# An accumulating indirect DMA ahead of the row gathers in the combine phase's GpSimd program

A Trainium2 kernel in raw Bass, reviewed for correctness before it was run.

## The reference

~~~python
import numpy as np
import jax
import jax.numpy as jnp
def _softmax(x, axis=-1):
    return jax.nn.softmax(x, axis=axis)
def _gelu(x):
    return jax.nn.gelu(x, approximate=True)
def _silu(x):
    return jax.nn.silu(x)
def _sigmoid(x):
    return jax.nn.sigmoid(x)
def _layernorm(x, axis=-1, eps=1e-05):
    m = jnp.mean(x, axis=axis, keepdims=True)
    v = jnp.var(x, axis=axis, keepdims=True)
    return (x - m) / jnp.sqrt(v + eps)
def _scatter_add(tgt, idx, src, axis=0):
    return tgt.at[idx].add(src)
def _segment_sum(src, seg, n):
    return jax.ops.segment_sum(src, seg, n)
kernel_name = 'mk_seq_postln_d1_jaxref_r4_9d5e8f'
def setup_inputs(seed: int=0):
    np.random.seed(seed)
    _w = jnp.asarray
    def _L0_attn_setup():
        import jax, jax.numpy as jnp
        import numpy as np
        B, S, HID = (1, 1024, 512)
        NH, D = (16, 128)
        RATIO, TOPK, WIN = (4, 8, 128)
        ROPE_DIM = D // 2
        EPS = 1e-06
        NEG = -1e+30
        def rmsnorm(x, w):
            return x * jax.lax.rsqrt(jnp.mean(x * x, axis=-1, keepdims=True) + EPS) * w
        def apply_rope(x, pos):
            half = ROPE_DIM // 2
            inv = 1.0 / 10000.0 ** (jnp.arange(half, dtype=x.dtype) * (2.0 / ROPE_DIM))
            ang = pos.astype(x.dtype)[:, None] * inv[None, :]
            cos, sin = (jnp.cos(ang), jnp.sin(ang))
            x1, x2, rest = (x[..., :half], x[..., half:ROPE_DIM], x[..., ROPE_DIM:])
            return jnp.concatenate([x1 * cos - x2 * sin, x1 * sin + x2 * cos, rest], axis=-1)
        key = jax.random.key(seed)
        ks = jax.random.split(key, 16)
        n = jax.random.normal
        s = 0.02
        return {'hidden_states': n(ks[0], (B, S, HID), jnp.float32), 'Wq': n(ks[1], (HID, NH * D)) * s, 'bq': jnp.zeros((NH * D,)), 'Wcmp': n(ks[2], (HID, 1)) * s, 'bcmp': jnp.zeros((1,)), 'Wk': n(ks[3], (HID, D)) * s, 'bk': jnp.zeros((D,)), 'Wv': n(ks[4], (HID, D)) * s, 'bv': jnp.zeros((D,)), 'Wlk': n(ks[5], (HID, NH * D)) * s, 'blk': jnp.zeros((NH * D,)), 'Wlv': n(ks[6], (HID, NH * D)) * s, 'blv': jnp.zeros((NH * D,)), 'qn_w': jnp.ones((D,)), 'kn_w': jnp.ones((D,)), 'Wo': n(ks[7], (NH * D, HID)) * s, 'bo': jnp.zeros((HID,))}
    _L0_attn_in = _L0_attn_setup()
    def _L0_ffn_setup():
        import jax, jax.numpy as jnp
        import numpy as np
        DIM = 512
        INTER = 352
        E = 16
        TOPK = 4
        G = 4
        TOPK_G = 2
        N_SHARED = 2
        ROUTE_SCALE = 1.0
        INIT_STD = 0.02
        B, S = (1, 512)
        key = jax.random.key(seed)
        ks = jax.random.split(key, 9)
        std = INIT_STD
        x = jax.random.normal(ks[0], (B, S, DIM), jnp.float32)
        gate_w = jax.random.normal(ks[1], (E, DIM), jnp.float32) * std
        expert_bias = jnp.zeros((E,), jnp.float32)
        w1 = jax.random.normal(ks[2], (E, DIM, INTER), jnp.float32) * std
        w3 = jax.random.normal(ks[3], (E, DIM, INTER), jnp.float32) * std
        w2 = jax.random.normal(ks[4], (E, INTER, DIM), jnp.float32) * std
        sh = N_SHARED * INTER
        sw1 = jax.random.normal(ks[5], (DIM, sh), jnp.float32) * std
        sw3 = jax.random.normal(ks[6], (DIM, sh), jnp.float32) * std
        sw2 = jax.random.normal(ks[7], (sh, DIM), jnp.float32) * std
        return {'x': x, 'gate_w': gate_w, 'expert_bias': expert_bias, 'w1': w1, 'w2': w2, 'w3': w3, 'sw1': sw1, 'sw2': sw2, 'sw3': sw3}
    _L0_ffn_in = _L0_ffn_setup()
    _d = {'L0_attn_hidden_states': _L0_attn_in['hidden_states'], 'L0_attn_Wq': _L0_attn_in['Wq'], 'L0_attn_bq': _L0_attn_in['bq'], 'L0_attn_Wcmp': _L0_attn_in['Wcmp'], 'L0_attn_bcmp': _L0_attn_in['bcmp'], 'L0_attn_Wk': _L0_attn_in['Wk'], 'L0_attn_bk': _L0_attn_in['bk'], 'L0_attn_Wv': _L0_attn_in['Wv'], 'L0_attn_bv': _L0_attn_in['bv'], 'L0_attn_Wlk': _L0_attn_in['Wlk'], 'L0_attn_blk': _L0_attn_in['blk'], 'L0_attn_Wlv': _L0_attn_in['Wlv'], 'L0_attn_blv': _L0_attn_in['blv'], 'L0_attn_qn_w': _L0_attn_in['qn_w'], 'L0_attn_kn_w': _L0_attn_in['kn_w'], 'L0_attn_Wo': _L0_attn_in['Wo'], 'L0_attn_bo': _L0_attn_in['bo'], 'L0_ffn_gate_w': _L0_ffn_in['gate_w'], 'L0_ffn_expert_bias': _L0_ffn_in['expert_bias'], 'L0_ffn_w1': _L0_ffn_in['w1'], 'L0_ffn_w2': _L0_ffn_in['w2'], 'L0_ffn_w3': _L0_ffn_in['w3'], 'L0_ffn_sw1': _L0_ffn_in['sw1'], 'L0_ffn_sw2': _L0_ffn_in['sw2'], 'L0_ffn_sw3': _L0_ffn_in['sw3']}
    _x0 = _d['L0_attn_hidden_states']
    _d['L0_attn_hidden_states'] = jax.random.normal(jax.random.fold_in(jax.random.key(seed), 1), (1, 2048, 512), dtype=_x0.dtype)
    del _x0
    return _d
def reference(L0_attn_hidden_states, L0_attn_Wq, L0_attn_bq, L0_attn_Wcmp, L0_attn_bcmp, L0_attn_Wk, L0_attn_bk, L0_attn_Wv, L0_attn_bv, L0_attn_Wlk, L0_attn_blk, L0_attn_Wlv, L0_attn_blv, L0_attn_qn_w, L0_attn_kn_w, L0_attn_Wo, L0_attn_bo, L0_ffn_gate_w, L0_ffn_expert_bias, L0_ffn_w1, L0_ffn_w2, L0_ffn_w3, L0_ffn_sw1, L0_ffn_sw2, L0_ffn_sw3):
    def _L0_attn_ref(hidden_states, Wq, bq, Wcmp, bcmp, Wk, bk, Wv, bv, Wlk, blk, Wlv, blv, qn_w, kn_w, Wo, bo):
        import jax, jax.numpy as jnp
        import numpy as np
        B, S, HID = (1, 1024, 512)
        NH, D = (16, 128)
        RATIO, TOPK, WIN = (4, 8, 128)
        ROPE_DIM = D // 2
        EPS = 1e-06
        NEG = -1e+30
        def rmsnorm(x, w):
            return x * jax.lax.rsqrt(jnp.mean(x * x, axis=-1, keepdims=True) + EPS) * w
        def apply_rope(x, pos):
            half = ROPE_DIM // 2
            inv = 1.0 / 10000.0 ** (jnp.arange(half, dtype=x.dtype) * (2.0 / ROPE_DIM))
            ang = pos.astype(x.dtype)[:, None] * inv[None, :]
            cos, sin = (jnp.cos(ang), jnp.sin(ang))
            x1, x2, rest = (x[..., :half], x[..., half:ROPE_DIM], x[..., ROPE_DIM:])
            return jnp.concatenate([x1 * cos - x2 * sin, x1 * sin + x2 * cos, rest], axis=-1)
        Bq, Sq, _ = hidden_states.shape
        C = Sq // RATIO
        scale = 1.0 / jnp.sqrt(jnp.float32(D))
        pos = jnp.arange(Sq)
        q = (hidden_states @ Wq + bq).reshape(Bq, Sq, NH, D).transpose(0, 2, 1, 3)
        q = apply_rope(rmsnorm(q, qn_w), pos)
        w_log = (hidden_states @ Wcmp + bcmp).reshape(Bq, C, RATIO)
        w_cmp = jax.nn.softmax(w_log, axis=-1)
        entries = jnp.einsum('bcr,bcrh->bch', w_cmp, hidden_states.reshape(Bq, C, RATIO, HID))
        block_ends = jnp.arange(1, C + 1) * RATIO - 1
        ck = apply_rope(rmsnorm(entries @ Wk + bk, kn_w), block_ends)
        cv = entries @ Wv + bv
        sc = jnp.einsum('bhsd,bcd->bhsc', q, ck) * scale
        causal = block_ends[None, None, None, :] <= pos[None, None, :, None]
        sc = jnp.where(causal, sc, NEG)
        tv, ti = jax.lax.top_k(sc, TOPK)
        sel = (tv > NEG / 2).astype(sc.dtype)
        m = jnp.max(tv, axis=-1, keepdims=True)
        e = jnp.exp(tv - m) * sel
        pw = e / jnp.maximum(e.sum(axis=-1, keepdims=True), 1e-09)
        v_g = cv[jnp.arange(Bq)[:, None, None, None], ti]
        ctx_sparse = jnp.einsum('bhsk,bhskd->bhsd', pw, v_g)
        lk = apply_rope(rmsnorm((hidden_states @ Wlk + blk).reshape(Bq, Sq, NH, D).transpose(0, 2, 1, 3), kn_w), pos)
        lv = (hidden_states @ Wlv + blv).reshape(Bq, Sq, NH, D).transpose(0, 2, 1, 3)
        nc = Sq // WIN
        qc = q.reshape(Bq, NH, nc, WIN, D)
        def windowize(x):
            prev = jnp.pad(x, ((0, 0), (0, 0), (WIN, 0), (0, 0)))[:, :, :-WIN].reshape(Bq, NH, nc, WIN, D)
            cur = x.reshape(Bq, NH, nc, WIN, D)
            return jnp.concatenate([prev, cur], axis=3)
        kw, vw = (windowize(lk), windowize(lv))
        i = jnp.arange(WIN)[:, None]
        j = jnp.arange(2 * WIN)[None, :]
        rel = i + WIN - j
        band = (rel >= 0) & (rel <= WIN)
        kpos_ok = jnp.arange(nc)[:, None, None] * WIN - WIN + j[None] >= 0
        mask = band[None] & kpos_ok
        sl = jnp.einsum('bhcqd,bhckd->bhcqk', qc, kw) * scale
        sl = jnp.where(mask[None, None], sl, NEG)
        pl = jax.nn.softmax(sl, axis=-1)
        ctx_local = jnp.einsum('bhcqk,bhckd->bhcqd', pl, vw).reshape(Bq, NH, Sq, D)
        merged = (ctx_sparse + ctx_local) * 0.5
        out = merged.transpose(0, 2, 1, 3).reshape(Bq, Sq, NH * D) @ Wo + bo
        return out
    def _L0_ffn_ref(x, gate_w, expert_bias, w1, w2, w3, sw1, sw2, sw3):
        import jax, jax.numpy as jnp
        import numpy as np
        DIM = 512
        INTER = 352
        E = 16
        TOPK = 4
        G = 4
        TOPK_G = 2
        N_SHARED = 2
        ROUTE_SCALE = 1.0
        INIT_STD = 0.02
        B, S = (1, 512)
        b, s, d = x.shape
        T = b * s
        xf = x.reshape(T, d)
        scores = jax.nn.sigmoid(xf @ gate_w.T)
        original_scores = scores
        scores = scores + expert_bias
        sg = scores.reshape(T, G, E // G)
        group_scores = sg.max(axis=-1)
        _, gidx = jax.lax.top_k(group_scores, TOPK_G)
        gmask = jnp.zeros((T, G), bool).at[jnp.arange(T)[:, None], gidx].set(True)
        masked = jnp.where(gmask[:, :, None], sg, -jnp.inf).reshape(T, E)
        _, idx = jax.lax.top_k(masked, TOPK)
        w = jnp.take_along_axis(original_scores, idx, axis=1)
        w = w / jnp.sum(w, axis=-1, keepdims=True)
        w = w * ROUTE_SCALE
        cw = jnp.zeros((T, E), x.dtype).at[jnp.arange(T)[:, None], idx].add(w)
        h = jax.nn.silu(jnp.einsum('td,edh->teh', xf, w1)) * jnp.einsum('td,edh->teh', xf, w3)
        y = jnp.einsum('teh,ehd,te->td', h, w2, cw)
        z = jax.nn.silu(xf @ sw1) * (xf @ sw3) @ sw2
        return (y + z).reshape(b, s, d)
    x = L0_attn_hidden_states
    x = _layernorm(x + _L0_attn_ref(x, L0_attn_Wq, L0_attn_bq, L0_attn_Wcmp, L0_attn_bcmp, L0_attn_Wk, L0_attn_bk, L0_attn_Wv, L0_attn_bv, L0_attn_Wlk, L0_attn_blk, L0_attn_Wlv, L0_attn_blv, L0_attn_qn_w, L0_attn_kn_w, L0_attn_Wo, L0_attn_bo), axis=-1)
    x = _layernorm(x + _L0_ffn_ref(x, L0_ffn_gate_w, L0_ffn_expert_bias, L0_ffn_w1, L0_ffn_w2, L0_ffn_w3, L0_ffn_sw1, L0_ffn_sw2, L0_ffn_sw3), axis=-1)
    return x
_drawn_inputs = setup_inputs
def setup_inputs(seed=0):
    import zlib
    import numpy as np
    out = dict(_drawn_inputs(seed))
    spreads = {'L0_attn_bq': (0.0, 0.372),
     'L0_attn_bk': (0.0, 0.375),
     'L0_attn_bv': (0.0, 0.1),
     'L0_attn_blk': (0.0, 0.8),
     'L0_attn_blv': (0.0, 0.1),
     'L0_attn_qn_w': (1.0, 0.6),
     'L0_attn_kn_w': (1.0, 0.6),
     'L0_attn_bo': (0.0, 0.1),
     'L0_ffn_expert_bias': (0.0, 0.416)}
    factors = {'L0_ffn_gate_w': 3.775, 'L0_ffn_w1': 2.803, 'L0_ffn_w2': 2.745, 'L0_ffn_w3': 2.745}
    for name, (base, spread) in spreads.items():
        noise = np.random.default_rng([zlib.crc32(name.encode()), seed]).standard_normal(out[name].shape)
        drawn = base * np.exp(spread * noise) if base else spread * noise
        out[name] = jnp.asarray(drawn.astype(out[name].dtype))
    for name, factor in factors.items():
        out[name] = (out[name] * factor).astype(out[name].dtype)
    return out
~~~

## The kernel before

This version passed the check below.

Parts that the change does not touch are left out, as marked.

~~~python
from contextlib import ExitStack
import numpy as np
import concourse.bass as bass
from concourse import mybir
F32 = mybir.dt.float32
F32R = mybir.dt.float32r
BF16 = mybir.dt.bfloat16
I32 = mybir.dt.int32
U32 = mybir.dt.uint32
ALU = mybir.AluOpType
ACT = mybir.ActivationFunctionType
AX = mybir.AxisListType
P = 128
S = 2048
HID = 512
KC = HID // P
NH = 16
D = 128
NT = S // P
RATIO = 4
C = S // RATIO
CB = C // P
EPT = P // RATIO
TOPK = 8
ROT = D // 4
CH = 512
NCH = S // CH
TPC = CH // P
EPS = 1e-6
LN_EPS = 1e-5
NEG = -1e30
FLOOR = -1e29
TAKEN = 3e38
INTER = 352
HB = 3
E = 16
NSH = 2
EG = 4
G = E // EG
PICK = 4
PICK_G = 2
MAXT = PICK * NT + E + 2
EARLY = NCH - 1
RING = 4
QUARTERS = 4
WCOLS = 2 * KC * INTER + HB * HID
HEAD_COLS = 3 * KC * D + 2 + D
# ... lines 48 to 53 left out
def build(nc, t):
    ctx = ExitStack()
    with ctx:
        def sb(name, shape, dt=F32, stack=ctx):
            return stack.enter_context(nc.sbuf_tensor(name, shape, dt))
        def sem(name, stack=ctx):
            return stack.enter_context(nc.semaphore(name))
        bank = [ctx.enter_context(nc.psum_tensor(f"bank{i}", [P, CH], F32)) for i in range(8)]
        acc = sb("acc", [P, NT, HID])
        ident = sb("ident", [P, P])
        xs = nc.dram_tensor("slots_in", [MAXT * P, HID], F32, kind="Internal").ap()
        ys = nc.dram_tensor("slots_out", [MAXT * P, HID], F32, kind="Internal").ap()
        zero_sem = sem("slots_zeroed")
        zero_count = 16 * (MAXT // 2 + (MAXT - PICK * NT) // 2)
        norm1 = (sb("ln1_mv", [P, NT, 2]), sb("ln1_rstd", [P, NT]), sb("ln1_bias", [P, NT]), sb("ln1_stats", [P, 4, 6]))
        att = ExitStack()
        with att:
            attention(nc, t, bank, acc, ident, norm1, (xs, ys), zero_sem, zero_count,
                      lambda n, s, d=F32: sb(n, s, d, att), lambda n: sem(n, att), sb)
        feed_forward(nc, t, bank, acc, ident, xs, ys, [(zero_sem, zero_count)],
                     sb, sem)
def attention(nc, t, bank, acc, ident, norm1, slots_dram, zero_sem, zero_count, sb, sem, sb_for):
# ... lines 76 to 90 left out
    bias_rows = nc.dram_tensor("bias_rows", [NH, 2 * D], F32, kind="Internal").ap()
# ... lines 92 to 96 left out
    with s1:
        compress(nc, t, bank, xhi, xlo, acc, ident, rope, band, diag, ck_hi, ck_lo, cv, bqk, blv, bo, wraw, whi, wlo,
                 bias_rows, (w_in, b_in, blv_in, w_high, w_low, bo_in), lambda n, s, d=F32: sb_for(n, s, d, s1),
                 lambda n: once.append(nc.alloc_semaphore(name=n)) or once[-1])
# ... lines 101 to 104 left out
def compress(nc, t, bank, xhi, xlo, acc, ident, rope, band, diag, ck_hi, ck_lo, cv, bqk, blv, bo, wraw, whi, wlo,
# ... lines 106 to 152 left out
    with nc.Block() as block:
# ... lines 154 to 286 left out
        def _(pool):
# ... lines 288 to 296 left out
            pool.wait_ge(tab_in, 32)
            pool.tensor_scalar(cos_end[0:2 * ROT, :], cos_sin[0:2 * ROT, ends], norm_w[0:2 * ROT, 0:1], None,
                               ALU.mult).then_inc(ends_done, 1)
            for half_ in range(2):
                pool.wait_ge(sin_in, 16 * (half_ + 1))
                pool.tensor_scalar(sin_end[:, half_ * (C // 2):(half_ + 1) * (C // 2)], sin[:, RATIO - 1:S // 2:RATIO],
                                   norm_w[0:2 * ROT, 2:3], None, ALU.mult).then_inc(ends_done, 1)
            for k in range(KC):
                pool.wait_ge(w_high, k + 1)
# ... lines 306 to 311 left out
        def _(dve):
# ... lines 313 to 320 left out
            dve.wait_ge(logits, NT)
            dve.tensor_scalar(logit[:, :], logit[:, :], bcmp[:, 0:1], None, ALU.add).then_inc(wstep, 1)
            dve.wait_ge(wturn, 1)
            dve.tensor_copy(by_tile[:, :], b_soft[0:NT, 0:P]).then_inc(wstep, 1)
# ... lines 325 to 390 left out
def heads(nc, t, bank, xhi, xlo, acc, ident, norm1, slots_dram, zero_sem, zero_count, rope, band, diag, qk_hi, qk_lo, cv,
          bqk, blv, bo, wraw, whi, wlo, bias_rows, head_sems, used_sems, sb, sem):
    w_in, b_in, blv_in, w_high, w_low, bo_in = head_sems
    KEEP = 4
    VKEEP = 8
    STEPS = 2 * NT
    W_AT = (1, 3, 5, 7)
    whi = [whi[0], sb("whi1", [P, KC, 3 * D], F32R)]
    wlo = [wlo[0], sb("wlo1", [P, KC, 3 * D], F32R)]
    WO_AT = 9
# ... lines 401 to 424 left out
    b_qkT = b_local[:, 2 * P:4 * P]
    xs, ys = slots_dram
    s_zero, s_const = sem("zeros_made"), sem("constants_made")
    wo_in = sem("wo_in")
# ... lines 429 to 446 left out
    class At:
        def __init__(self, i, j, first, last):
# ... lines 449 to 457 left out
            self.final = last and 0 <= j < STEPS and j // NT == 1
    def steps(i, first=False, last=False):
        for j in range(-2 if first else 0, STEPS + (8 if last else 0)):
            yield lambda off, j=j: At(i, j + off, first, last)
# ... lines 462 to 545 left out
    def dve_select(dve, a):
# ... lines 547 to 562 left out
        if tile == 0:
            dve.tensor_scalar(lifted[:, :], two, FLOOR, -1.0, ALU.max, ALU.mult).then_inc(s_lift, 1)
            dve.wait_ge(s_lift, a.head * 2 + 1)
            dve.wait_ge(s_rstd, n + 1)
            dve.tensor_scalar(nbias[:, a.slot, :], lifted[:, :], rstd[:, a.slot, 0:1], None, ALU.mult).then_inc(s_bias, 1)
        else:
            dve.tensor_scalar(nbias[:, a.slot, :], two, -1.0, rstd[:, a.slot, 0:1], ALU.mult, ALU.mult).then_inc(s_bias, 1)
# ... lines 570 to 580 left out
    def dve_keep(dve, a):
# ... lines 582 to 588 left out
        if a.tile == 0:
            dve.tensor_scalar(total[:, a.slot, :], total[:, a.slot, :], 1e-9, None, ALU.max).then_inc(s_lift, 1)
            dve.wait_ge(s_lift, a.head * 2 + 2)
        dve.reciprocal(share[:, a.slot, :], total[:, a.slot, :]).then_inc(s_share, 1)
# ... lines 593 to 614 left out
    def dve_ln_eps(dve, a):
        dve.wait_ge(s_lnmv, a.tile + 1)
        dve.tensor_scalar(ln_rstd[:, a.tile:a.tile + 1], ln_mv[:, a.tile, 1:2], LN_EPS, None, ALU.add).then_inc(s_lneps, 1)
    def dve_ln_bias(dve, a):
        dve.wait_ge(s_lnr, a.tile + 1)
# ... lines 620 to 732 left out
    NP = NH // 2
    with nc.Block() as block:
        @block.sync
        def _(sp):
            def head_of(h):
                return t["wh"][bass.ds(h, 1), :, :].rearrange("o p c -> (o p) c")
            def load_w(h):
                sp.wait_ge(w_low, h * KC)
                sp.dma_start(wraw[:, :, :, :].rearrange("p a k d -> p (a k d)"), head_of(h)[:, 0:3 * KC * D]).then_inc(w_in, 16)
            def load_wo(h):
                wait_for(sp, s_wol, h)
                sp.dma_start(wo[:, :], t["Wo"][bass.ds(h * D, D), :]).then_inc(wo_in, 16)
            def load_bias(h, par):
                sp.wait_ge(s_nat, h * NT - NT)
                sp.dma_start(bqk[:, par, :], bias_rows[bass.ds(h, 1), :].broadcast_to([P, 2 * D])).then_inc(b_in[par], 16)
                sp.wait_ge(s_ctxl, h * NT - NT)
                sp.dma_start(blv[:, par:par + 1], head_of(h)[0:1, 3 * KC * D + 2:HEAD_COLS].rearrange("o d -> d o")).then_inc(blv_in[par], 16)
# ... lines 750 to 755 left out
            sp.wait_ge(s_zero, 1)
            for n in range(MAXT // 4):
                zero(n, xs)
            for h in (2, 3):
                load_w(h)
                load_wo(h)
                load_bias(h, h % 2)
            for n in range(MAXT // 4, MAXT // 2):
                zero(n, xs)
            for n in range(PICK * NT // 2, MAXT // 2):
                zero(n, ys)
            with sp.Fori(2, NP) as i:
                for par in range(2):
# ... lines 769 to 788 left out
        def _(pool):
# ... lines 790 to 794 left out
            for i in range(NP):
                pool_pair(pool, i, first=i == 0, last=i == NP - 1)
def feed_forward(nc, t, bank, acc, ident, xs, ys, zeroed, sb_in, sem_in):
    whole = ExitStack()
    def sb(name, shape, dt=F32, stack=whole):
# ... lines 800 to 802 left out
    with whole:
        slots = sb("slots", [P, NT, PICK], U32)
        pick_w = sb("pick_w", [P, NT, PICK])
        tile_expert = sb("tile_expert", [P, MAXT], I32)
        first_tile = sb("first_tile", [P, E + 1], I32)
        mv = sb("mv", [P, NT, 2])
# ... lines 809 to 813 left out
        ring_lo = sb("ring_lo", [P, RING, WCOLS], F32R)
        staged = sb("staged0", [P, WCOLS])
        s_piece = [sem(f"piece_in{j}") for j in range(QUARTERS)]
        x_in = sem("xslot_in")
        front(nc, t, bank, acc, ident, xs, zeroed, slots, pick_w, tile_expert, first_tile, neghalf, x, x_in,
              ring_hi, ring_lo, staged, s_piece, sb, sem)
        routed(nc, t, bank, ident, xs, ys, tile_expert, first_tile, x, x_in, ring_hi, ring_lo, staged, s_piece, sb, sem)
        combine(nc, t, bank, acc, ident, ys, slots, pick_w, mv, rstd, neghalf, stats, ring_hi, ring_lo, staged, sb, sem)
def quarter(q):
    return slice(q * WCOLS // QUARTERS, (q + 1) * WCOLS // QUARTERS)
def three_products(pe, out, hi_lo_w, hi_lo_x, first, last):
    (wh_, wl_), (xh_, xl_) = hi_lo_w, hi_lo_x
    pe.matmul(out, wl_, xh_, start=first, stop=False)
    pe.matmul(out, wh_, xl_, start=False, stop=False)
    return pe.matmul(out, wh_, xh_, start=False, stop=last)
def w13_cols(w, k):
    at = (w * KC + k) * INTER
# ... lines 831 to 834 left out
def front(nc, t, bank, acc, ident, xs, zeroed, slots, pick_w, tile_expert, first_tile, neghalf, x, x_in,
          whi, wlo, staged, s_piece, sb, sem):
    NB = NSH * HB
    POOL_BLOCKS = 4
    RAWS = 3
    PAD = 8
    PIECES = 3 * QUARTERS
    st = ExitStack()
    with st:
# ... lines 844 to 850 left out
        logitT = work[0:E, 0:CH]
        byt = work[:, 0:MAXT * E // 2].bitcast(BF16).rearrange("p (t e) -> p t e", e=E)
        gateT = sb("gateT", [P, KC, E], F32, st)
        ebias = sb("ebias", [P, E], F32, st)
# ... lines 855 to 860 left out
        trib = sb("trib", [P, 2, P], BF16, st)
        ramp = sb("ramp", [P, MAXT], F32, st)
        tiles = [sb(f"tiles{i}", [P, PAD + E], F32, st) for i in range(2)]
        upto = sb("upto", [P, E], F32, st)
        load = sb("load", [P, E], F32, st)
        texp = sb("texp", [P, MAXT], F32, st)
        slot4 = sb("slot4", [P, NT, PICK], F32, st)
        csum = sb("csum", [P, NT], F32, st)
# ... lines 869 to 916 left out
        with nc.Block() as block:
            @block.sync
            def _(sp):
                def load_piece(i):
# ... lines 921 to 923 left out
                    q = i % QUARTERS
                    sp.dma_start(staged[:, quarter(q)], t["wexp"][e, :, quarter(q)]).then_inc(s_piece[q], 16)
                sp.dma_start(gateT[:, :, :], t["gateT"].rearrange("(k p) e -> p k e", p=P)).then_inc(g_in, 16)
                for i in range(QUARTERS):
                    load_piece(i)
                sp.dma_start(ebias[:, :], t["ebias"].broadcast_to([P, E])).then_inc(w_in, 16)
                sp.dma_start(tri, t["tri"]).then_inc(w_in, 16)
                sp.dma_start(ramp[:, :], t["ramp"].broadcast_to([P, MAXT])).then_inc(w_in, 16)
                for i in range(QUARTERS, PIECES + QUARTERS):
                    load_piece(i)
# ... lines 934 to 937 left out
            def _(pe):
# ... lines 939 to 1006 left out
                def counts():
                    pe.wait_ge(s_pick, 1)
                    picks = pickedb[:, :, :].rearrange("p n e -> p (n e)")
                    pe.matmul(b_count, trib[:, 0, :], picks, start=True, stop=False)
                    for m in range(1, NT):
                        pe.matmul(b_count[:, m * E:NT * E], trib[:, 1, :], picks[:, 0:(NT - m) * E], start=False,
                                  stop=(m == NT - 1))
                    for m in range(NT):
# ... lines 1015 to 1045 left out
            def _(act):
# ... lines 1047 to 1050 left out
                def piece_high(i):
                    s, cols = piece(i)
                    act.wait_ge(s_piece[i % QUARTERS], 16 * (i // QUARTERS + 1))
                    act.copy(whi[:, s, cols], staged[:, cols]).then_inc(s_whi, 1)
                def x_high(c, k):
                    act.wait_ge(s_xt, c * KC + k + 1)
# ... lines 1057 to 1100 left out
            def _(pool):
                def piece_low(i):
                    s, cols = piece(i)
                    pool.wait_ge(s_whi, i + 1)
                    pool.tensor_tensor(wlo[:, s, cols], staged[:, cols], whi[:, s, cols].bitcast(F32),
                                       ALU.subtract).then_inc(s_wlo, 1)
                pool.memset(neghalf[:, :], -0.5)
# ... lines 1108 to 1118 left out
                for n in range(NT):
                    for k in range(PICK):
                        pool.indirect_dma_start(xs[:, :], bass.IndirectOffsetOnAxis(ap=slots[:, n, k:k + 1], axis=0),
                                                acc[:, n, :], None, bounds_check=MAXT * P - 1,
                                                oob_is_err=False).then_inc(s_scat[n // TPC], 16)
                    if n % 2:
                        pool.wait_ge(s_scat[n // TPC], 16 * PICK * (n % TPC + 1))
# ... lines 1126 to 1128 left out
            def _(dve):
# ... lines 1130 to 1151 left out
                for x_ in (*runs, *tiles):
                    zeroed_ = x_[:, :, :] if len(x_.shape) == 3 else x_[:, :]
                    then(dve.memset(zeroed_, 0.0))
                then(dve.tensor_scalar(texp[:, 0:E], ramp[:, 0:E], float(P), None, ALU.mult))
                for c in range(NCH):
                    dve.wait_ge(s_gl, (c + 1) * KC)
# ... lines 1158 to 1167 left out
                for o in range(G):
# ... lines 1169 to 1173 left out
                    if o:
                        then(dve.tensor_tensor(cmp[:, :, 0:o], other.to_broadcast([P, NT, o]), gbest[:, :, 0:o], ALU.is_gt))
                        then(dve.tensor_tensor(grank[:, :, 0:o], grank[:, :, 0:o], cmp[:, :, 0:o], ALU.add))
                then(dve.tensor_scalar(grank[:, :, :], grank[:, :, :], float(PICK_G), None, ALU.is_lt))
                gm = grank[:, :, :].unsqueeze(3).to_broadcast([P, NT, G, EG])
                c4 = choice[:, :, :].rearrange("p n (g e) -> p n g e", e=EG)
# ... lines 1180 to 1205 left out
                then(dve.tensor_reduce(load[:, :], by16[:, :, :], AX.X, ALU.add))
                then(dve.tensor_scalar(flat_run(tiles[0], 0), load[:, :], 1.0, None, ALU.max))
                then(dve.tensor_scalar(load[:, :], load[:, :], 1.0, None, ALU.max))
                total = flat_run(running(tiles[0], [tiles[1], tiles[0]], flat_run), 0)
                then(dve.scalar_tensor_tensor(upto[:, :], total, 1.0, load[:, :], ALU.add, ALU.subtract))
                then(dve.tensor_scalar(load[:, :], upto[:, :], float(P), None, ALU.mult))
                then(dve.tensor_tensor(slotf[:, :, :], within, load[:, :].unsqueeze(1).to_broadcast([P, NT, E]), ALU.add))
                dve.nop().then_inc(s_count, 1)
                halves = (choice, cmp)
                for k in range(PICK):
                    then(dve.scalar_tensor_tensor(halves[k % 2][:, :, :], place, float(k + 1), slotf[:, :, :],
                                                  ALU.is_equal, ALU.mult))
                    then(dve.tensor_reduce(slot4[:, :, k:k + 1], halves[k % 2][:, :, :], AX.X, ALU.add))
                dve.tensor_copy(slots[:, :, :], slot4[:, :, :]).then_inc(s_slots, 1)
                def shares():
                    then(dve.tensor_tensor(sig[:, :, :], sig[:, :, :], picked, ALU.mult))
# ... lines 1222 to 1230 left out
                def first_tiles():
                    then(dve.tensor_scalar(load[:, :], total, 1.0, None, ALU.add))
                    then(dve.tensor_copy(first_tile[:, E:E + 1], load[:, E - 1:E]))
                    then(dve.tensor_copy(first_tile[:, 0:E], upto[:, :]))
                    then(dve.tensor_tensor(byt[:, :, :], ramp[:, :].unsqueeze(2).to_broadcast([P, MAXT, E]),
                                           upto[:, :].unsqueeze(1).to_broadcast([P, MAXT, E]), ALU.is_ge))
                    then(dve.tensor_reduce(texp[:, :], byt[:, :, :], AX.X, ALU.add))
                    then(dve.tensor_scalar(texp[:, :], texp[:, :], -1.0, 0.0, ALU.add, ALU.max))
# ... lines 1239 to 1265 left out
def routed(nc, t, bank, ident, xs, ys, tile_expert, first_tile, x, x_in, whi, wlo, staged, s_piece, sb, sem):
    st = ExitStack()
    with st:
# ... lines 1269 to 1282 left out
        LAST = E + NSH - 1
        def first_of(eng, e):
            return eng.value_load(first_tile[0:1, e:e + 1], min_val=e + 1, max_val=MAXT - 1)
        def staged_in(eng, f, q):
            if f == 1:
# ... lines 1288 to 1292 left out
        with nc.Block() as block:
            @block.sync
            def _(sp):
                def load(g):
                    r = sp.snap(g * P)
                    sp.wait_ge(s_xt, g - 1)
                    sp.dma_start(x[:, :], xs[bass.ds(r, P), :]).then_inc(x_in, 16)
                with sp.Fori(1, first_of(sp, E)) as g:
                    load(g + 1)
            @block.gpsimd
            def _(pool):
                pool.memset(spare[:, :], 0.0).then_inc(s_w, QUARTERS)
                for f in range(1, LAST + 1):
# ... lines 1306 to 1309 left out
                    for q in range(QUARTERS):
                        done = (f - 1) * QUARTERS + q + 1
                        staged_in(pool, f, q)
                        pool.tensor_copy(whi[:, f % RING, quarter(q)], staged[:, quarter(q)]).then_inc(s_hi, 1)
                        pool.wait_ge(s_hi, done)
                        pool.tensor_tensor(wlo[:, f % RING, quarter(q)], staged[:, quarter(q)],
                                           whi[:, f % RING, quarter(q)].bitcast(F32), ALU.subtract).then_inc(s_w, 1)
                        if f < LAST:
                            pool.wait_ge(s_w, QUARTERS + done)
                            pool.dma_start(staged[:, quarter(q)], t["wexp"][f + 1, :, quarter(q)]).then_inc(st_in[q], 16)
                end = first_of(pool, E)
                pool.wait_ge(y_out, end * 16 + 16)
                pool.wait_ge(x_in, end * 16)
            @block.tensor
            def _(pe):
# ... lines 1325 to 1348 left out
                def down(g):
                    e = pe.value_load(tile_expert[0:1, bass.ds(g - 1, 1)], min_val=0, max_val=E - 1)
                    at = pe.snap((e % RING) * WCOLS)
                    pe.wait_ge(s_hlo, g)
                    for b in range(HB):
                        rows = hb_rows(b)
                        cols = bass.ds(at + w2_cols(b)[0], HID)
                        mm = three_products(pe, b_dn[:, :], (hhi[0:rows, b, :], hlo[0:rows, b, :]),
                                            (flat(whi)[0:rows, cols], flat(wlo)[0:rows, cols]), b == 0, b == HB - 1)
# ... lines 1358 to 1364 left out
                        up(g, 1, e % RING)
                        turn(g + 1)
                        down(g)
                end = first_of(pe, E)
                turn_hidden(end)
                down(end)
            @block.scalar
            def _(act):
                def x_high(g):
                    act.wait_ge(s_xt, g)
                    act.copy(xhi[:, :, :], b_xt[:, :].rearrange("p (k t) -> p k t", k=KC)).then_inc(s_xhi, 1)
                def h_high(g):
                    act.wait_ge(s_ht, g)
                    act.copy(hhi[:, 0:2, :], b_ht[:, 0:2 * P].rearrange("p (b t) -> p b t", b=2))
                    rows = hb_rows(2)
                    act.copy(hhi[0:rows, 2, :], b_ht[0:rows, 2 * P:3 * P]).then_inc(s_hhi, 1)
                def y_store(g):
                    r = act.snap((g - 1) * P)
                    act.wait_ge(s_dn, g)
                    act.wait_ge(y_out, g * 16)
                    act.copy(y[:, :], b_dn[:, :]).then_inc(s_y, 1)
                    act.wait_ge(s_y, g)
                    act.dma_start(ys[bass.ds(r, P), :], y[:, :]).then_inc(y_out, 16)
                x_high(1)
                end = first_of(act, E)
                with act.Fori(1, end) as g:
                    act.wait_ge(s_u1, g)
                    act.activation(gate[:, :], b_u1[:, 0:INTER], ACT.Silu).then_inc(s_silu, 1)
                    h_high(g)
                    x_high(g + 1)
                    y_store(g)
                h_high(end)
                y_store(end)
            @block.vector
            def _(dve):
                def x_low(g):
                    dve.wait_ge(s_xhi, g)
                    dve.tensor_tensor(xlo[:, :, :], b_xt[:, :].rearrange("p (k t) -> p k t", k=KC),
                                      xhi[:, :, :].bitcast(F32), ALU.subtract).then_inc(s_xlo, 1)
                def h_low(g):
                    dve.wait_ge(s_hhi, g)
                    dve.tensor_tensor(hlo[:, 0:2, :], b_ht[:, 0:2 * P].rearrange("p (b t) -> p b t", b=2),
                                      hhi[:, 0:2, :].bitcast(F32), ALU.subtract)
                    rows = hb_rows(2)
                    dve.tensor_tensor(hlo[0:rows, 2, :], b_ht[0:rows, 2 * P:3 * P],
                                      hhi[0:rows, 2, :].bitcast(F32), ALU.subtract).then_inc(s_hlo, 1)
                dve.memset(hid[:, :], 0.0).then_inc(s_h, 1)
                dve.memset(y[:, :], 0.0).then_inc(y_out, 16)
                x_low(1)
                end = first_of(dve, E)
                with dve.Fori(1, end) as g:
                    h_low(g)
                    dve.wait_ge(s_silu, g)
                    dve.wait_ge(s_u3, g)
                    dve.tensor_tensor(hid[:, :], gate[:, :], b_u3[:, 0:INTER], ALU.mult).then_inc(s_h, 1)
                    x_low(g + 1)
                h_low(end)
def combine(nc, t, bank, acc, ident, ys, slots, pick_w, mv, rstd, neghalf, stats, whi, wlo, staged, sb, sem):
    st = ExitStack()
    with st:
        NG = 4
        LAG = 3
        NB = NSH * HB
        LATE = EARLY * TPC
        got = [area[:, half * PICK * HID:(half + 1) * PICK * HID].rearrange("p (k d) -> p k d", k=PICK)
               for area in (whi[:, 3, :].bitcast(F32), staged) for half in range(2)]
        spare_hi = whi[:, 2, :]
        xhi, xlo = (spare_hi[:, j * KC * CH:(j + 1) * KC * CH].rearrange("p (k c) -> p k c", k=KC) for j in range(2))
        hhi, hlo = (wlo[:, j, 0:NB * CH].rearrange("p (b c) -> p b c", b=NB) for j in (2, 3))
        gate = [sb(f"late_gate{i}", [P, CH], F32, st) for i in range(2)]
        hid = [sb("late_hid", [P, CH], F32, st)] * 2
        s_got = [sem(f"got{i}", st) for i in range(NG)]
        s_sum, s_st, s_mv, s_eps, s_pow, s_done, s_store = (sem(x, st) for x in (
            "ln2_sum", "ln2_stats", "ln2_mv", "ln2_eps", "ln2_pow", "ln2_done", "ln2_store"))
        s_xt, s_xhi, s_xlo, s_up, s_silu, s_hid, s_hhi, s_hlo, s_y, s_late = (sem(x, st) for x in (
            "late_xt", "late_xhi", "late_xlo", "late_up", "late_silu", "late_hid", "late_hhi", "late_hlo", "late_y",
            "late_added"))
        s_bias = sem("ln2_bias", st)
        b_y = (bank[6], bank[7], bank[0], bank[1])
        def slot(s):
            return (E + s) % RING
        with nc.Block() as block:
            @block.tensor
            def _(pe):
                for k in range(KC):
                    wait_for(pe, s_xlo, k - 1)
                    for i in range(TPC):
                        mm = pe.transpose(bank[k % 2][:, i * P:(i + 1) * P], acc[:, LATE + i, k * P:(k + 1) * P],
                                          ident[:, :])
                    mm.then_inc(s_xt, 1)
                pe.wait_ge(s_xlo, KC)
                for q in range(NB):
                    s, b = divmod(q, HB)
                    rows = hb_rows(b)
                    wait_for(pe, s_hid, q - 1)
                    for w in range(2):
                        for k in range(KC):
                            at = w13_cols(w, k)[0] + b * P
                            mm = three_products(pe, bank[2 + 2 * w + q % 2][0:rows, :],
                                                (whi[:, slot(s), at:at + rows], wlo[:, slot(s), at:at + rows]),
                                                (xhi[:, k, :], xlo[:, k, :]), k == 0, k == KC - 1)
                    mm.then_inc(s_up, 1)
                pe.wait_ge(s_hlo, NB)
                for i in range(TPC):
                    cols = slice(i * P, (i + 1) * P)
                    for q in range(NB):
                        s, b = divmod(q, HB)
                        rows = hb_rows(b)
                        lo_, hi_ = w2_cols(b)
                        mm = three_products(pe, b_y[i][:, :], (hhi[0:rows, q, cols], hlo[0:rows, q, cols]),
                                            (whi[0:rows, slot(s), lo_:hi_], wlo[0:rows, slot(s), lo_:hi_]),
                                            q == 0, q == NB - 1)
                    mm.then_inc(s_y, 1)
            @block.scalar
            def _(act):
                for k in range(KC):
                    act.wait_ge(s_xt, k + 1)
                    act.copy(xhi[:, k, :], bank[k % 2][:, :]).then_inc(s_xhi, 1)
                def silu(q):
                    rows = hb_rows(q % HB)
                    act.wait_ge(s_up, q + 1)
                    act.activation(gate[q % 2][0:rows, :], bank[2 + q % 2][0:rows, :], ACT.Silu).then_inc(s_silu, 1)
                def normed(n):
                    act.wait_ge(s_bias, n + 1)
                    act.activation(acc[:, n, :], acc[:, n, :], ACT.Identity, bias=mv[:, n, 1:2],
                                   scale=rstd[:, n:n + 1]).then_inc(s_done, 1)
                silu(0)
                for q in range(NB):
                    rows = hb_rows(q % HB)
                    act.wait_ge(s_hid, q + 1)
                    act.copy(hhi[0:rows, q, :], hid[q % 2][0:rows, :]).then_inc(s_hhi, 1)
                    if q + 1 < NB:
                        silu(q + 1)
                    normed(q)
                for n in range(NB, NT):
                    normed(n)
            @block.gpsimd
            def _(pool):
                def gather(n):
                    if n >= NG:
                        pool.wait_ge(s_sum, PICK * (n - NG + 1))
                    for k in range(PICK):
                        pool.indirect_dma_start(got[n % NG][:, k, :], None, ys[:, :],
                                                bass.IndirectOffsetOnAxis(ap=slots[:, n, k:k + 1], axis=0),
                                                bounds_check=MAXT * P - 1, oob_is_err=False).then_inc(s_got[n % NG], 16)
                    if n:
                        pool.wait_ge(s_got[(n - 1) % NG], 16 * PICK * ((n - 1) // NG + 1))
                def power(n):
                    pool.wait_ge(s_eps, n + 1)
                    pool.tensor_tensor(rstd[:, n:n + 1], rstd[:, n:n + 1], neghalf[:, :], ALU.pow).then_inc(s_pow, 1)
                for n in range(NT):
                    gather(n)
                    if n >= LAG:
                        power(n - LAG)
                for n in range(NT - LAG, NT):
                    power(n)
            @block.vector
            def _(dve):
                def less_mean(n):
                    dve.wait_ge(s_pow, n + 1)
                    dve.scalar_tensor_tensor(mv[:, n, 1:2], mv[:, n, 0:1], -1.0, rstd[:, n:n + 1],
                                             ALU.mult, ALU.mult).then_inc(s_bias, 1)
                def late_block(q):
                    rows = hb_rows(q % HB)
                    dve.wait_ge(s_silu, q + 1)
                    dve.tensor_tensor(hid[q % 2][0:rows, :], gate[q % 2][0:rows, :], bank[4 + q % 2][0:rows, :],
                                      ALU.mult).then_inc(s_hid, 1)
                    dve.wait_ge(s_hhi, q + 1)
                    dve.tensor_tensor(hlo[0:rows, q, :], hid[q % 2][0:rows, :], hhi[0:rows, q, :].bitcast(F32),
                                      ALU.subtract).then_inc(s_hlo, 1)
                for k in range(KC):
                    dve.wait_ge(s_xhi, k + 1)
                    dve.tensor_tensor(xlo[:, k, :], bank[k % 2][:, :], xhi[:, k, :].bitcast(F32),
                                      ALU.subtract).then_inc(s_xlo, 1)
                for n in range(NT):
                    if n >= LATE:
                        dve.wait_ge(s_y, n - LATE + 1)
                        dve.tensor_tensor(acc[:, n, :], acc[:, n, :], b_y[n - LATE][:, :], ALU.add).then_inc(s_late, 1)
                        dve.wait_ge(s_late, n - LATE + 1)
                    dve.wait_ge(s_got[n % NG], 16 * PICK * (n // NG + 1))
                    for k in range(PICK):
                        if k:
                            dve.wait_ge(s_sum, PICK * n + k)
                        dve.scalar_tensor_tensor(acc[:, n, :], got[n % NG][:, k, :], pick_w[:, n, k:k + 1],
                                                 acc[:, n, :], ALU.mult, ALU.add).then_inc(s_sum, 1)
                    if 1 <= n <= NB:
                        late_block(n - 1)
                    dve.wait_ge(s_sum, PICK * (n + 1))
                    dve.bn_stats(stats[:, n % 2, :], acc[:, n, :]).then_inc(s_st, 1)
                    dve.wait_ge(s_st, n + 1)
                    dve.bn_aggr(mv[:, n, :], stats[:, n % 2, :]).then_inc(s_mv, 1)
                    dve.wait_ge(s_mv, n + 1)
                    dve.tensor_scalar(rstd[:, n:n + 1], mv[:, n, 1:2], LN_EPS, None, ALU.add).then_inc(s_eps, 1)
                    if n:
                        less_mean(n - 1)
                less_mean(NT - 1)
            @block.sync
            def _(sp):
                for n in range(NT):
                    sp.wait_ge(s_done, n + 1)
                    sp.dma_start(t["out"][n * P:(n + 1) * P, :], acc[:, n, :]).then_inc(s_store, 16)
                sp.wait_ge(s_store, 16 * NT)
def kernel(**inputs):
    import concourse.bacc as bacc
    from concourse.bass_utils import run_bass_kernel_spmd as run
    a = {n.replace("L0_attn_", "").replace("L0_ffn_", "f_"): np.ascontiguousarray(x) for n, x in inputs.items()}
    x = a["hidden_states"][0]
    def by_head(w):
        return w.reshape(KC, P, NH, D).transpose(2, 1, 0, 3).reshape(NH, P, KC * D)
    wh = np.concatenate([
        by_head(a["Wq"]), by_head(a["Wlk"]), by_head(a["Wlv"]),
        a["bq"].reshape(NH, D, 1), a["blk"].reshape(NH, D, 1),
        np.broadcast_to(a["blv"].reshape(NH, 1, D), (NH, P, D)),
    ], axis=2)
    w1 = np.concatenate([a["f_w1"], a["f_sw1"].reshape(HID, NSH, INTER).transpose(1, 0, 2)])
    w3 = np.concatenate([a["f_w3"], a["f_sw3"].reshape(HID, NSH, INTER).transpose(1, 0, 2)])
    w2 = np.concatenate([a["f_w2"], a["f_sw2"].reshape(NSH, INTER, HID)])
    ne = E + NSH
    w2 = np.concatenate([w2, np.zeros((ne, HB * P - INTER, HID), np.float32)], axis=1)
    w13 = np.stack([w1, w3], axis=1).reshape(ne, 2, KC, P, INTER).transpose(0, 3, 1, 2, 4).reshape(ne, P, -1)
    wexp = np.concatenate([w13, w2.reshape(ne, HB, P, HID).transpose(0, 2, 1, 3).reshape(ne, P, -1)], axis=2)
    inv = np.float32(1.0) / np.float32(10000.0) ** (np.arange(ROT, dtype=np.float32) * np.float32(2.0 / (2 * ROT)))
    ang = np.arange(S, dtype=np.float32)[None, :] * inv.astype(np.float32)[:, None]
    cos, sin = np.cos(ang).astype(np.float32), np.sin(ang).astype(np.float32)
    cos_t = np.concatenate([cos, cos, np.ones((P - 2 * ROT, S), np.float32)])
    sin_t = np.concatenate([sin, -sin, sin, -sin])
    q, k = np.arange(P)[:, None], np.arange(2 * P)[None, :]
    sel = np.stack([(k[:, :P] == j * EPT + q // RATIO).astype(np.float32) for j in range(TPC)], axis=1)
    rel = q + P - k
    band = np.where((rel >= 0) & (rel <= P), 0.0, NEG).astype(np.float32)
    diag = np.where(np.arange(EPT)[None, :] * RATIO + RATIO - 1 <= q, 0.0, NEG).astype(np.float32)
    arrays = {
        "x": x, "sel": sel, "Wcmp": a["Wcmp"].reshape(1, HID), "bcmp": a["bcmp"].reshape(1, 1), "Wk": a["Wk"], "Wv": a["Wv"],
        "norm_w": np.stack([a["kn_w"], a["qn_w"], np.concatenate([a["kn_w"][:2 * ROT], a["qn_w"][:2 * ROT]])], axis=1), "bk": a["bk"].reshape(D, 1), "bv": a["bv"].reshape(1, D),
        "bo": a["bo"].reshape(1, HID), "wh": wh, "Wo": a["Wo"], "gateT": a["f_gate_w"].T,
        "ebias": a["f_expert_bias"].reshape(1, E), "wexp": wexp,
        "tri": np.stack([np.triu(np.ones((P, P), np.float32), 1), np.ones((P, P), np.float32)], axis=1),
        "ramp": np.arange(MAXT, dtype=np.float32).reshape(1, MAXT),
        "ident": np.eye(P, dtype=np.float32), "cos": cos_t, "sin": sin_t, "band": band, "diag": diag,
    }
    arrays = {n: np.ascontiguousarray(v) for n, v in arrays.items()}
    nc = bacc.Bacc("TRN2", target_bir_lowering=False, num_devices=1)
    t = {n: nc.dram_tensor(f"in_{n}", v.shape, F32, kind="ExternalInput").ap() for n, v in arrays.items()}
    out = nc.dram_tensor("out", [1, S, HID], F32, kind="ExternalOutput").ap()
    t["out"] = out[0, :, :]
    build(nc, t)
    r = run(nc, [{f"in_{n}": v for n, v in arrays.items()}], core_ids=[0])
    return r.results[0]["out"]
~~~

## The change

Before the gather loop of `combine`, the GpSimd queue issues one indirect DMA with `compute_op=ALU.add`. It adds the first `HID` columns of `staged` onto the `ys` rows named by the first pick of the first token tile. The DMA signals on `s_got[0]`, and the queue waits for its 16 before gathering, so the gathers read the rows after the accumulate has landed. The rest of the phase keeps its structure: a four-deep ring of gathered picks, weighted sums on VectorE, and the final layer norm.

~~~diff
--- before.py
+++ after.py
@@ -1511,8 +1511,11 @@
                         pool.wait_ge(s_got[(n - 1) % NG], 16 * PICK * ((n - 1) // NG + 1))
                 def power(n):
                     pool.wait_ge(s_eps, n + 1)
                     pool.tensor_tensor(rstd[:, n:n + 1], rstd[:, n:n + 1], neghalf[:, :], ALU.pow).then_inc(s_pow, 1)
+                pool.indirect_dma_start(ys[:, :], bass.IndirectOffsetOnAxis(ap=slots[:, 0, 0:1], axis=0), staged[:, 0:HID], None,
+                                        bounds_check=MAXT * P - 1, oob_is_err=False, compute_op=ALU.add).then_inc(s_got[0], 16)
+                pool.wait_ge(s_got[0], 16)
                 for n in range(NT):
                     gather(n)
                     if n >= LAG:
                         power(n - LAG)
~~~

## The check

The check is the build for the chip, then a run in the instruction-level simulator with its race detector on. The run must end, and the outputs must be finite and agree with the reference within bounds. The ways it can end:

A. it passes
B. a data race: two accesses to the same memory (SBUF, PSUM or DRAM) that nothing orders, a PSUM bank conflict among them
C. a semaphore race: a wait that different increments can meet, or an increment or clear that is not ordered with a wait and can change what the wait sees
D. deadlock or hang: instructions wait on each other for ever, whether the build finds the cycle, the simulator stops, or the run times out
E. NaN or inf turns up in an output or on the way
F. wrong values: finite, but they differ from the reference by more than the check allows
G. a read of memory that was never written or still holds another tile's data, or an access out of bounds
H. the build refuses the kernel: no space, an operand or instruction that the hardware rules do not allow, or a check of the builder such as low-precision accumulation
I. the chip stops the program with an error

## The review, before the run

**Semaphore counts on `s_got[0]` (least trusted).** The added DMA does `.then_inc(s_got[0], 16)`, and `pool.wait_ge(s_got[0], 16)` follows at once. That wait has only one possible source, so it is sound.

The semaphore is never brought back to zero, and no later threshold on it was raised.
- `gather(0)` issues `PICK` = 4 DMAs, each adding 16 to `s_got[0]`. The count goes from 16 to 80, where it used to go from 0 to 64.
- VectorE's wait for n = 0 is `dve.wait_ge(s_got[n % NG], 16 * PICK * (n // NG + 1))`, which is still 64.
- The wait inside `gather(1)`, `pool.wait_ge(s_got[(n - 1) % NG], 16 * PICK * ((n - 1) // NG + 1))`, is also still 64.

Before the change, 64 meant that all four gathers had landed. Now 16 + 3·16 = 64, so any three of the four meet it. Partial completions of all four can meet it too, since each DMA's 16 is made of separate +1s from separate engines. The DMA page of the Trainium skill says that DMAs in flight on one queue are not ordered on completion, and that an intermediate count does not tell which bytes have landed. The wait therefore no longer names a fixed set of increments.

The same surplus repeats for n = 4, 8 and 12. Their waits are 128, 192 and 256, while the totals issued are 144, 208 and 272. No explicit wait asks for the full 272 of the last gather on this semaphore.

**Buffer `got[0]`.** It is written by the four gathers and read by `dve.scalar_tensor_tensor(acc[:, n, :], got[n % NG][:, k, :], ...)`. With the wait one DMA short, the read of one slice, for example k = 3, is not ordered after its write. The three earlier VectorE operations only give it time. This is the data-race face of the same fault. Which name comes first depends on whether the detector judges the wait or the access; the wait executes first.

**`s_got[1..3]`.** These have unchanged totals of 64 per trip against thresholds of 64 per trip. Safe.

**`ys` in DRAM.** In `routed`, GpSimd waits `y_out` up to `end * 16 + 16`, so every store has landed before `combine`. The accumulate finishes before any gather is issued, through the added wait of 16. Destination rows within the DMA are distinct, because each token's pick has its own slot. Safe.

**`staged` reuse.** `staged` also backs `got[2]` and `got[3]`, which later gathers overwrite. The added wait finishes the read of `staged[:, 0:HID]` before `gather(2)`. Its last fill in `routed` is waited for by `staged_in`. It is initialised memory, so no unwritten read.

**Values.** `staged` is not zero. The last load is `t["wexp"][f + 1, ...]` with f + 1 = `LAST` = 17, a shared expert. Its first 512 columns are `sw1` weights of spread about 0.02. They are added to 128 rows of `ys` and scaled by a pick share of roughly 0.25, an error near 0.005 before the layer norm on tokens 0 to 127. The reference has no such term. That is wrong arithmetic, but it shows only after the run and may be small against the bound.

**Deadlock.** Counts only rise, so every wait is met sooner. None.

**Build.** Source and destination are both float32. The accumulate is issued from GpSimd, the engine that supports it. Shapes are [128, 512] against one offset per partition, like the existing scatter into `xs`. Little risk.

**NaN.** `got[0]` lies over old weights in `whi[:, 3, :]`, so stale bytes are finite.

Chances: A 3%, B 22%, C 62%, D 1%, E 1%, F 7%, G 1%, H 3%, I 0%.

Forecast: C.

## The result

The version failed with a semaphore race.

~~~text
SemaphoreRace: DVE (I-32005) waits for semaphore $204 got0 >= 64, which can be met by Pool (I-31741) (incremented it to 16), Pool (I-31745) (incremented it to 32), Pool (I-31748) (incremented it to 48), Pool (I-31751) (incremented it to 64) and also by Pool (I-31741) (incremented it to 16), Pool (I-31748) (incremented it to 48), Pool (I-31751) (incremented it to 64), Pool (I-31754) (incremented it to 80): on hardware the wait may pass after either.
~~~

## The repair

A later version passed the same check. Against the failing version:

~~~diff
--- before.py
+++ after.py
@@ -1434,18 +1434,19 @@
         gate = [sb(f"late_gate{i}", [P, CH], F32, st) for i in range(2)]
         hid = [sb("late_hid", [P, CH], F32, st)] * 2
         s_got = [sem(f"got{i}", st) for i in range(NG)]
         s_sum, s_st, s_mv, s_eps, s_pow, s_done, s_store = (sem(x, st) for x in (
             "ln2_sum", "ln2_stats", "ln2_mv", "ln2_eps", "ln2_pow", "ln2_done", "ln2_store"))
         s_xt, s_xhi, s_xlo, s_up, s_silu, s_hid, s_hhi, s_hlo, s_y, s_late = (sem(x, st) for x in (
             "late_xt", "late_xhi", "late_xlo", "late_up", "late_silu", "late_hid", "late_hhi", "late_hlo", "late_y",
             "late_added"))
         s_bias = sem("ln2_bias", st)
+        s_test = sem("acc_test", st)
         b_y = (bank[6], bank[7], bank[0], bank[1])
         def slot(s):
             return (E + s) % RING
         with nc.Block() as block:
             @block.tensor
             def _(pe):
                 for k in range(KC):
                     wait_for(pe, s_xlo, k - 1)
                     for i in range(TPC):
@@ -1507,20 +1508,20 @@
                         pool.indirect_dma_start(got[n % NG][:, k, :], None, ys[:, :],
                                                 bass.IndirectOffsetOnAxis(ap=slots[:, n, k:k + 1], axis=0),
                                                 bounds_check=MAXT * P - 1, oob_is_err=False).then_inc(s_got[n % NG], 16)
                     if n:
                         pool.wait_ge(s_got[(n - 1) % NG], 16 * PICK * ((n - 1) // NG + 1))
                 def power(n):
                     pool.wait_ge(s_eps, n + 1)
                     pool.tensor_tensor(rstd[:, n:n + 1], rstd[:, n:n + 1], neghalf[:, :], ALU.pow).then_inc(s_pow, 1)
                 pool.indirect_dma_start(ys[:, :], bass.IndirectOffsetOnAxis(ap=slots[:, 0, 0:1], axis=0), staged[:, 0:HID], None,
-                                        bounds_check=MAXT * P - 1, oob_is_err=False, compute_op=ALU.add).then_inc(s_got[0], 16)
-                pool.wait_ge(s_got[0], 16)
+                                        bounds_check=MAXT * P - 1, oob_is_err=False, compute_op=ALU.add).then_inc(s_test, 16)
+                pool.wait_ge(s_test, 16)
                 for n in range(NT):
                     gather(n)
                     if n >= LAG:
                         power(n - LAG)
                 for n in range(NT - LAG, NT):
                     power(n)
             @block.vector
             def _(dve):
                 def less_mean(n):
~~~

## Which parts matter

Each of these was run through the same check:

- only the part of the repair at lines 1443 to 1443 (from `b_y = (bank[6], bank[7], bank[0], bank[1])`) of the failing version: failed with a semaphore race, as before

## Why

The cause is one semaphore given a new increment while its old thresholds stayed. The added DMA ends with `compute_op=ALU.add).then_inc(s_got[0], 16)`. `s_got[0]` was already the completion count for the gathers into `got[0]`.

Counted in Pool's program order, five increments reach `got0` before `gather(4)`. The first is the added DMA, and the next four are the k = 0 to 3 DMAs of `gather(0)`. They bring the count to 16, 32, 48, 64 and 80.

The tool's message shows the same five values. So I-31741 is the added DMA, and I-31745, I-31748, I-31751 and I-31754 are k = 0, 1, 2 and 3.

The wait it names is VectorE's `dve.wait_ge(s_got[n % NG], 16 * PICK * (n // NG + 1))`. In that line the threshold 64 on `got0` occurs only at n = 0, where it is 16·4·1. At n = 4 it is already 128.

The added DMA is always in the sum, because `pool.wait_ge(s_got[0], 16)` completes before any gather is issued. That leaves 48 to be found among four gathers worth 64, so any three of them meet the wait.

The tool lists two such sets. One is I-31741 with k = 0, 1, 2, and leaves out k = 3. The other is I-31741 with k = 1, 2, 3, and leaves out k = 0. No wait orders the increments of these four gathers in flight together, so VectorE may start on `got[0]` with one slice still arriving.

Without the added DMA, 64 needed all four gathers, and that version passed. The surplus of 16 never leaves. The waits at n = 4, 8 and 12 ask for 128, 192 and 256, while 144, 208 and 272 are issued. Pool's own wait in `gather(1)`, also 64 on this semaphore, is loose by the same arithmetic. The message names only the VectorE wait.

The repair declares `s_test = sem("acc_test", st)`, then moves both the increment and the wait of the added DMA to it. `s_got[0]` again receives exactly 64 per round, so every threshold on it names one set of increments. `s_test` has one increment of 16 and one wait for 16, so the accumulate still lands before the first gather. This cures the race and does not merely quiet the report, because the missing completion is really waited for again.

The run of the part at line 1443 covers the declaration alone. It failed as before, so the working change is the redirected `then_inc` and `wait_ge`. Those two lines need the declaration for their name to exist, and by themselves they were not run. Raising by 16 the VectorE and `gather` thresholds on `s_got[0]`, but not the added wait for 16, should also remove the ambiguity (not run).

The repair leaves the arithmetic alone. The DMA still adds `staged[:, 0:HID]` to rows of `ys`, a term the reference does not have. The repaired version passed, so the deviation lies within the check's bounds. How large it is, no run shows. Nor does any run show whether VectorE actually read a late slice in the failing version.

## On a chip

It could do harm on a chip: VectorE may multiply a `got[0]` slice before its gather has landed, and so use old bytes of `whi[:, 3, :]`. The DMA page of the Trainium skill supports this, since it says DMAs are not ordered on completion, and it reports stale data on trn2 when two DMAs in flight shared one semaphore. No chip run is shown.

## The review in hindsight

The review was right. The deciding step was to total the increments against an unchanged threshold: "16 + 3·16 = 64, so any three of the four meet it". The tool's two sets are two instances of that sentence.

It also weighed the data-race face of the same fault and put the semaphore race first on the ground that "the wait executes first". The message does name the wait.

Its note on values also held up. It found that `staged` holds shared-expert weights, called the addition wrong arithmetic, and judged that it "may be small against the bound". The repaired version keeps that addition and passed. The estimate of about 0.005 itself remains unmeasured.

## What to carry to other kernels

When an operation is added that signals an existing semaphore, recount every later wait on that semaphore, on every engine, since an extra 16 at the start lowers the meaning of all absolute thresholds after it. A wait placed right after the new increment can be sound and still leave the surplus behind. Give a one-off DMA its own semaphore, as the passing version does. The DMA page of the Trainium skill advises one semaphore per in-flight slot for the same reason.
